# A change to a kernel

A Trainium2 kernel in raw Bass. Each change is traced through the code before it is run; then its result is given, and at the end why.

## The inputs

From the reference program:

~~~python
kernel_name = 'mk_macaron_d1_jaxref_r8_d0baf5'
~~~

The reference program's inputs, by name, type and shape:

~~~text
L0_attn_x: float32 [4, 1024, 128]
L0_attn_w_q12: float32 [128, 256]
L0_attn_w_k12: float32 [128, 256]
L0_attn_w_v: float32 [128, 128]
L0_attn_lambda_q1: float32 [128]
L0_attn_lambda_k1: float32 [128]
L0_attn_lambda_q2: float32 [128]
L0_attn_lambda_k2: float32 [128]
L0_ffn_Wr: float32 [8, 128]
L0_ffn_br: float32 [8]
L0_ffn_W1: float32 [8, 512, 128]
L0_ffn_b1: float32 [8, 512]
L0_ffn_W2: float32 [8, 128, 512]
L0_ffn_b2: float32 [8, 128]
L0_ffn_gamma: float32 [128]
L0_ffn_beta: float32 [128]
~~~

## The kernel

This version passes the check below. Parts that the changes do not touch are left out, as marked.

~~~python
import concourse.bass as bass
from concourse import mybir
import itertools
from contextlib import ExitStack
F32 = mybir.dt.float32
F32R = mybir.dt.float32r
I32 = mybir.dt.int32
ALU = mybir.AluOpType
ACT = mybir.ActivationFunctionType
AX_X = mybir.AxisListType.X
PE, DVE, ACTE = mybir.EngineType.PE, mybir.EngineType.DVE, mybir.EngineType.Activation
P = 128
class Steps:
    def __init__(self, eng, sem):
        self.eng, self.sem, self.n = eng, sem, 0
    def then(self, ins):
        ins.then_inc(self.sem, 1)
        self.n += 1
        self.eng.wait_ge(self.sem, self.n)
def macaron_kernel(nc, x_in, w_q12, w_k12, w_v, lq1, lk1, lq2, lk2, Wr, br, W1, b1, W2, b2, gamma, beta, out):
    BATCHES, S, D = x_in.shape
    E, F, _ = W1.shape
    TB = S // P
    NT = BATCHES * TB
    N = BATCHES * S
    FC = F // P
    PAIRS = 2 * TB
    GB = BATCHES // 2
    GN = GB * S
# ... lines 30 to 34 left out
    EPS = 1e-5
# ... lines 36 to 38 left out
    QG = 4
# ... lines 40 to 42 left out
    results = nc.dram_tensor("results", [2 * N, D], F32).ap()
    ctx = ExitStack()
    with ctx:
        def sb(name, cols, dt=F32, parts=P):
            return ctx.enter_context(nc.sbuf_tensor(name, [parts, cols], dt))
        def sem(name):
            return ctx.enter_context(nc.semaphore(name))
# ... lines 50 to 53 left out
        tgt = sb("tgt", NT * D)
# ... lines 55 to 57 left out
        gammab, betab = sb("gammab", D), sb("betab", D)
        brb = sb("brb", E)
        wrT = sb("wrT", E)
        wr = tgt[0:E, 0:D]
        b1r = tgt[0:E * FC, 6 * D:7 * D]
# ... lines 63 to 66 left out
        nhalf = sb("nhalf", TB)
        st_x, st_r = sb("st_x", TB * 6), sb("st_r", TB * 6)
        LN = 4
        mvs, rss, nms = sb("mv", LN * TB * 2), sb("rs", LN * TB), sb("nm", LN * TB)
# ... lines 71 to 112 left out
        cmp1, after, found = zb[:, 0:E * GT], lent(PAIRS * E), lent(PAIRS)
# ... lines 114 to 117 left out
        zs = [zb, xmh[:, :].bitcast(F32), xml[:, :].bitcast(F32), scratch[:, 0:PAIRS * D]]
        sums = [sum_r, xn[0], xn[1], scratch[:, 5 * S + (2 * TB * QG - TB) * P:]]
# ... lines 120 to 123 left out
        ss, so = sb("ss", TB), sb("so", TB)
        (router_loaded, router_ready, w_loaded, small_loaded, masks_made, pool_step, dve_step, wT_ps, w1_sb, w2_sb, wr_ps,
         lam_in, lam_ps, lam_exp, ln_stats, ln_rstd, rows_ready, rows_copied, tgtT_ps, tgtT_sb, logits_ps, lg_read,
         gap_ready, gap_exp, cnt_ready, prefix_ps, slots_ready, table_ready, pads_sent,
         xT_ps, xT_sb, hT_ps, hT_sb, y_ps, y_sb,
         z_used, xn_ready, xnT_ps, xnTh_sb, xnTl_sb, qkT_ps, qkT_sb, M_ps, M_sb, xm_ps, xmh_sb, xml_sb,
         s_ps, nb_ready, p_ready, diff_ready, dT_ps, dT_sb, oT_ps, oT_sb, o_ps, values_added, beta_added,
         ss_ready, so_ready, weighted, scaled, x_done, stored) = (sem(n) for n in (
            "router_loaded", "router_ready", "w_loaded", "small_loaded", "masks_made", "pool_step", "dve_step", "wT_ps",
            "w1_sb", "w2_sb", "wr_ps", "lam_in", "lam_ps", "lam_exp", "ln_stats", "ln_rstd", "rows_ready",
            "rows_copied", "tgtT_ps", "tgtT_sb", "logits_ps", "lg_read", "gap_ready", "gap_exp", "cnt_ready",
            "prefix_ps", "slots_ready", "table_ready", "pads_sent", "xT_ps", "xT_sb",
            "hT_ps", "hT_sb", "y_ps", "y_sb", "z_used", "xn_ready",
            "xnT_ps", "xnTh_sb", "xnTl_sb", "qkT_ps", "qkT_sb", "M_ps", "M_sb", "xm_ps", "xmh_sb", "xml_sb",
# ... lines 138 to 143 stand in the diff
        x_loaded = [sem(f"x_loaded{b}") for b in range(BATCHES)]
        xt_loaded = [sem(f"xt_loaded{r}") for r in range(RING)]
        rows_sent = [sem(f"rows_sent{par}") for par in range(2)]
        went_by = sem("went_by")
        z_loaded = [sem(f"z_loaded{h}") for h in range(2)]
        y_sent = [sem(f"y_sent{r}") for r in range(RING)]
        y_written = [sem(f"y_written{r}") for r in range(RING)]
        x_v = x_in.rearrange("b (p j) d -> b p (j d)", p=P)
        out_v = out.rearrange("b (p j) d -> b p (j d)", p=P)
        results_v = results.rearrange("(b p j) d -> b p (j d)", p=P, b=BATCHES)
        row_places = [t.rearrange("p (j k r) -> p j k r", j=TB, k=2)
                      for t in (rowbuf[:, 0:TB * 2 * ROW], rowbuf[:, TB * 2 * ROW:], more_rows[:, 0:TB * 2 * ROW], more_rows[:, TB * 2 * ROW:])]
        def rows_bank(a):
            return 6 if a < BATCHES else 7
# ... lines 158 to 171 left out
        mv = [mvs[:, i * 2 * TB:(i + 1) * 2 * TB].rearrange("p (j c) -> p j c", c=2) for i in range(LN)]
        rs, nm = ([t[:, i * TB:(i + 1) * TB] for i in range(LN)] for t in (rss, nms))
# ... lines 174 to 182 left out
        def over_experts(t):
            return t[:, :].unsqueeze(2).broadcast_to([P, TB, E])
        def over_tiles(t):
            return t[:, :].unsqueeze(2).broadcast_to([P, E, TB])
# ... lines 187 to 208 left out
        def halves_of(tiles):
            return range(tiles * TB // 2, (tiles + 1) * TB // 2)
        def choose_tile(b):
            return 0 if b == BATCHES - 1 else 2
        def wait_apart(eng, *waits):
            for sem, v in waits:
                eng.wait_ge(sem, v)
# ... lines 216 to 218 left out
        def _(sp):
            for b in range(BATCHES):
                sp.dma_start(x[:, b * TB * D:(b + 1) * TB * D], x_v[b]).then_inc(x_loaded[b], 16)
            sp.dma_start(raw1.rearrange("f (g d) -> f g d", d=D), W1.rearrange("e (c f) d -> f (e c) d", f=P)).then_inc(w_loaded, 16)
            sp.dma_start(raw2.rearrange("d (e f) -> d e f", e=E), W2.rearrange("e d f -> d e f")).then_inc(w_loaded, 16)
            sp.dma_start(qkw[:, 0:2 * D], w_q12).then_inc(small_loaded, 16)
            sp.dma_start(qkw[:, 2 * D:4 * D], w_k12).then_inc(small_loaded, 16)
            sp.dma_start(wv[:, :], w_v).then_inc(small_loaded, 16)
            for i, l in enumerate((lq1, lk1, lq2, lk2)):
                sp.dma_start(lamv[:, i:i + 1], l.rearrange("(d a) -> d a", a=1)).then_inc(small_loaded, 16)
            sp.dma_start(gammab[:, :], gamma.partition_broadcast(P)).then_inc(small_loaded, 16)
            sp.dma_start(betab[:, :], beta.partition_broadcast(P)).then_inc(small_loaded, 16)
            sp.dma_start(blocks_v[:, :, B2_AT:BLOCK], b2.partition_broadcast(P)).then_inc(small_loaded, 16)
            sp.wait_ge(masks_made, 1)
            for g in range(2):
                sp.dma_start(rows[g][E * REGION:, :], padrows[:, :]).then_inc(pads_sent, 16)
            def pad(g, e):
                at = sp.value_load(carry_i[0:1, g * E + e:g * E + e + 1], min_val=0, max_val=E * REGION)
                sp.dma_start(rows[g][bass.ds(at, P), :], padrows[:, :]).then_inc(pads_sent, 16)
            def group_ready(p, g):
                sp.wait_ge(table_ready, 2 * p + g + 1)
                sp.wait_ge(pads_sent, 16 * (2 + E * (2 * p + g + 1)))
                for par in range(2):
                    sp.wait_ge(rows_sent[par], 16 * PAIRS * (2 * p + g + 1))
            def load(p, s):
                T, g = SLOTS * p + s, s // GSLOTS
                r = T % RING
                at = sp.value_load(row_of[0:1, s:s + 1], min_val=0, max_val=E * REGION)
                if T >= RING:
                    wait_apart(sp, (xT_ps, T - RING + 1))
                if T >= RING and p:
                    wait_apart(sp, y_gone(T))
                sp.dma_start(xt[:, r * ROW:(r + 1) * ROW], rows[g][bass.ds(at, P), :]).then_inc(xt_loaded[r], 16)
            def write_y(s):
                r = s % RING
                wait_apart(sp, (y_sb, s + 1))
                sp.dma_start(yrows[s // GSLOTS][s % GSLOTS * P:(s % GSLOTS + 1) * P, :], ys[:, r * D:(r + 1) * D]).then_inc(y_written[r], 16)
            def all_sent(g):
                for r in range(RING):
                    sp.wait_ge(y_sent[r], sent(SLOTS + GSLOTS * (g + 1), r) - sent(SLOTS, r))
            def pads(p, g):
                sp.wait_ge(counts_ready, 2 * p + g + 1)
# ... lines 261 to 264 left out
            sp.wait_ge(wT_ps, 2 * E)
# ... lines 266 to 275 left out
            pads(1, 0)
            group_ready(1, 0)
            sp.wait_ge(dT_ps, TB * BATCHES)
            sp.wait_ge(ss_ready, GROUPS * (BATCHES - 1) + 1)
            for s in range(SLOTS):
                if s == 30:
                    sp.wait_ge(counts_ready, 4)
                if 30 <= s < 30 + E:
                    pad(1, s - 30)
                if s == GSLOTS:
                    group_ready(1, 1)
                load(1, s)
                if s == GSLOTS + RING - 1:
                    all_sent(0)
                    for b in range(GB):
# ... lines 291 to 301 stand in the diff
            pool.memset(ident[:, :], 0.0)
            pool.memset(upper[:, :], 1.0)
            pool.memset(ones[:, :], 1.0)
            pool.memset(nhalf[:, :], -0.5)
            pool.memset(onesE[:, :], 1.0)
            pool.memset(padrows[:, :], 0.0)
            pool.memset(segm[:, :], 1.0)
            pool.iota(dest[:, :], [[2 * S, BATCHES], [2, TB], [1, 2]], base=0, channel_multiplier=2 * TB)
            pool.iota(base[:, :], [[REGION, E]], base=0, channel_multiplier=0, allow_small_or_imprecise_dtypes=True)
            pool.iota(first[:, :], [[-1, E], [0, TB]], base=E, channel_multiplier=0, allow_small_or_imprecise_dtypes=True)
            pool.iota(tile128[:, :], [[P, GT]], base=0, channel_multiplier=0, allow_small_or_imprecise_dtypes=True)
            steps.then(pool.iota(sidx[:, :], [[1, GSLOTS]], base=0, channel_multiplier=0, allow_small_or_imprecise_dtypes=True))
            pool.affine_select(out=ident[:, :], in_=ident[:, :], compare_op=ALU.not_equal, fill=1.0, base=0,
                               pattern=[[-1, P]], channel_multiplier=1)
            pool.affine_select(out=upper[:, :], in_=upper[:, :], compare_op=ALU.is_gt, fill=0.0, base=0,
                               pattern=[[1, P]], channel_multiplier=-1)
            pool.iota(padrows[:, D:ROW].bitcast(I32), [[0, 1]], base=2 * N, channel_multiplier=1)
# ... lines 319 to 330 stand in the diff
                for i in pieces:
                    j, k = i // 2, i % 2
                    pool.indirect_dma_start(rows[b // GB], bass.IndirectOffsetOnAxis(slot_v[:, b, j, k:k + 1], 0),
                                            rows_of(p, b)[:, j, k, :], None).then_inc(rows_sent[b % 2], 16)
            def gather(b, pieces):
                for i in pieces:
                    j, k = i // 2, i % 2
                    if i == 0:
                        wait_apart(pool, (found_rows, b + 1))
                    if i % TB == 0 and b:
                        wait_apart(pool, (z_used, 2 * b + i // TB - 1))
                    pool.indirect_dma_start(zb[:, i * D:(i + 1) * D], None, yrows[b // GB],
                                            bass.IndirectOffsetOnAxis(slot[:, b * PAIRS + i:b * PAIRS + i + 1], 0)).then_inc(z_loaded[i // TB], 16)
            def all_written(g):
                for r in range(RING):
# ... lines 346 to 353 left out
            def value_scale(b, g):
                pool.wait_ge(ss_ready, GROUPS * b + g + 1)
                part = slice(g * QG, (g + 1) * QG)
                steps.then(pool.tensor_scalar(so[:, part], ss[:, part], OUT_GAIN / D, OUT_GAIN * EPS, ALU.mult, ALU.add))
                steps.then(pool.tensor_tensor(so[:, part], so[:, part], nhalf[:, 0:QG], ALU.pow))
                pool.tensor_tensor(so[:, part], so[:, part], r1[:, part], ALU.mult).then_inc(so_ready, 1)
            for b in range(BATCHES):
                rstd(b)
            for b in range(GB):
                scatter(0, b)
            for s in range(SLOTS):
                wait_apart(pool, (y_sb, s + 1))
                if s < 2 * PAIRS:
                    scatter(0, GB + s // PAIRS, range(s % PAIRS, s % PAIRS + 1))
# ... lines 368 to 372 left out
                if s in (MERGE_AT + 12, MERGE_AT + 22):
                    rstd(BATCHES + (s - MERGE_AT - 12) // 10)
            all_written(1)
            n = BATCHES + 2
            for b in range(BATCHES):
# ... lines 378 to 380 left out
                if after:
                    rstd(n)
                    n += 1
                if last:
                    value_scale(b - 1, 1)
                    rstd(n)
                    n += 1
                if after:
                    if b < 2:
                        gather(b + 2, range(4))
                    rstd(n)
# ... lines 392 to 395 left out
                    scatter(1, b - 2, range(10))
                if b == BATCHES - 1:
                    scatter(1, b - 2)
                value_scale(b, 0)
            assert n == 4 * BATCHES - 1
            scatter(1, BATCHES - 2, range(6))
            value_scale(BATCHES - 1, 1)
            scatter(1, BATCHES - 2, range(6, 12))
            rstd(n)
            scatter(1, BATCHES - 2, range(12, PAIRS))
            for s in range(SLOTS):
                send(s)
                if ROWS_AT <= s < ROWS_AT + TB:
                    i = 2 * (s - ROWS_AT)
# ... lines 410 to 417 stand in the diff
            act.dma_start(b1r, b1.rearrange("e (c f) -> (e c) f", f=P)).then_inc(router_loaded, 16)
            act.dma_start(brb[:, :], br.partition_broadcast(P)).then_inc(router_loaded, 16)
            def weights(experts):
                for g in experts:
                    act.wait_ge(wT_ps, 2 * g + 1)
                    act.activation(blocks_v[:, g, 0:F], bank(g % 2), ACT.Copy).then_inc(w1_sb, 1)
            def normalise(dst, src, n, tiles=range(TB)):
                act.wait_ge(ln_rstd, n + 1)
                for j in tiles:
                    ins = act.activation(dst(j), src[:, j * D:(j + 1) * D], ACT.Identity, scale=rs[n % LN][:, j:j + 1], bias=nm[n % LN][:, j:j + 1])
                return ins
            def make_rows(p, b, n, tiles=range(TB)):
                if p:
                    act.wait_ge(rows_sent[b % 2], 16 * PAIRS * (BATCHES // 2 + b // 2))
                ins = normalise(lambda j: rows_of(p, b)[:, j, 0, 0:D], x[:, b * TB * D:(b + 1) * TB * D], n, tiles)
                if tiles[-1] == TB - 1:
                    ins.then_inc(rows_ready, 1)
            def make_xn(b, n, tiles=range(TB)):
                ins = normalise(lambda j: xn[b % 2][:, j * D:(j + 1) * D], x[:, b * TB * D:(b + 1) * TB * D], n, tiles)
                if tiles[-1] == TB - 1:
                    ins.then_inc(xn_ready, 1)
            def copy_rows(p, b):
# ... lines 440 to 442 left out
                act.activation(tgt[:, b * TB * D:(b + 1) * TB * D].rearrange("p (j d) -> p j d", j=TB), rb, ACT.Copy).then_inc(rows_copied, 1)
# ... lines 444 to 497 left out
            def attention(b, n):
# ... lines 499 to 511 left out
                for i in range(TB):
# ... lines 513 to 519 left out
                    if i == TB - 1:
# ... lines 521 to 527 left out
                        if after:
                            make_xn(b + 1, n + after + last, halves_of(1))
# ... lines 530 to 543 left out
                    if after and i in (2, 3):
                        ins = normalise(lambda j: sum_r[:, j * D:(j + 1) * D], sum_r, n, halves_of(i - 2))
                        if i == 3:
                            ins.then_inc(scaled, 1)
                    if last and after and i in (4, 5):
                        make_rows(1, b - 1, n + after, halves_of(i - 4))
                    if last and not after and i == 4:
                        make_rows(1, b - 1, n)
                    if after and i == 6:
                        make_xn(b + 1, n + after + last, halves_of(0))
                if after:
                    copy_xm(b + 1)
                    squares(b, 0)
                else:
                    o_copy(b, 0)
                    gap(a)
                    squares(b, 0)
                    copy_rows(1, b - 1)
                if last and after:
                    copy_tgtT(a, 1)
                dT_copy(b, TB - 2)
# ... lines 565 to 578 stand in the diff
                for i in range(2):
                    copy_tgtT(BATCHES * p + b, i)
                copy_rows(p, b)
            act.wait_ge(masks_made, 1)
            act.activation(ss[:, :], nhalf[:, :], ACT.Identity)
            act.wait_ge(wr_ps, 1)
            for b in range(BATCHES):
                turned_rows(0, b, b)
                gap(b)
                if b == 0:
                    weights(range(E))
                if b == 1:
                    act.wait_ge(lam_ps, 1)
                    act.activation(lame[:, :], bank(5, 0, 2), ACT.Exp).then_inc(lam_exp, 1)
            n = BATCHES + 1
# ... lines 594 to 606 left out
            for s in range(-2, SLOTS):
# ... lines 608 to 612 left out
                if s in (STATS_AT + 6, STATS_AT + 7):
                    j = 4 * (s - STATS_AT - 6)
                    make_rows(1, b, n, range(j, j + 4))
                if s in (TURN_AT, TURN_AT + 2):
                    copy_tgtT(a, (s - TURN_AT) // 2)
                if s == TURN_AT + 3:
                    copy_rows(1, b)
                if s == CHOOSE_AT + 3:
                    gap(a)
                if s == GSLOTS - 1:
                    act.wait_ge(table_ready, 4)
                for f in range(GB):
                    weight = s - LAST_AT - 4 * f
                    if 0 <= weight < 4:
                        weigh(f, range(2 * weight, 2 * weight + 2))
# ... lines 628 to 636 stand in the diff
                pe.matmul(o, ah, bh, start=True, stop=False)
                pe.matmul(o, ah, bl, start=False, stop=False)
                return pe.matmul(o, al, bh, start=False, stop=True)
            def router_weights():
                pe.wait_ge(masks_made, 1)
                pe.wait_ge(router_loaded, 48)
                pe.transpose(bank(4, 0, E), wr[:, :], ident[0:E, 0:E])
                pe.transpose(bank(4, E, E + E * FC), b1r, ident[0:E * FC, 0:E * FC]).then_inc(wr_ps, 1)
            def weights(experts):
                pe.wait_ge(w_loaded, 32)
                for g in experts:
                    if g >= 2:
                        pe.wait_ge(w1_sb, g - 1)
                        pe.wait_ge(w2_sb, g - 1)
                    for c in range(FC):
# ... lines 652 to 721 left out
            def multiply_M(b):
                pe.wait_ge(xnTh_sb, b + 1)
                pe.wait_ge(xnTl_sb, b + 1)
                for m in range(4):
                    if b:
                        pe.wait_ge(p_ready, 2 * TB * b - 1 + m // 2)
                    c, h = slice((m // 2) * D, (m // 2 + 1) * D), slice((m % 2) * 512, (m % 2 + 1) * 512)
                    three(bank(m), Mh[:, c], Ml[:, c], xnTh[:, h], xnTl[:, h]).then_inc(xm_ps, 1)
            def scores(b, i):
                for m in range(2):
                    if i:
                        pe.wait_ge(p_ready, 2 * (TB * b + i) + m - 1)
                    for h in range(2):
# ... lines 735 to 737 left out
                        c, k = slice(m * S + i * P, m * S + (i + 1) * P), slice(h * 512, (h + 1) * 512)
# ... lines 739 to 862 left out
        def _(dve):
# ... lines 864 to 870 left out
            def small_weights():
                dve.wait_ge(small_loaded, 16 * N_SMALL)
                dve.tensor_scalar(gammab[:, :], gammab[:, :], 0.5, None, ALU.mult)
                dve.tensor_scalar(betab[:, :], betab[:, :], 0.5, None, ALU.mult)
                dve.tensor_tensor(lamp[:, 0:1], lamv[:, 0:1], lamv[:, 1:2], ALU.mult)
                dve.tensor_tensor(lamp[:, 1:2], lamv[:, 2:3], lamv[:, 3:4], ALU.mult).then_inc(lam_in, 1)
# ... lines 877 to 880 left out
            def minus_lambda():
                dve.wait_ge(lam_exp, 1)
                steps.then(dve.tensor_tensor(nlam[:, :], lame[:, 1:2], lame[:, 0:1], ALU.subtract))
                steps.then(dve.tensor_scalar(nlam[:, :], nlam[:, :], -LAMBDA_INIT, None, ALU.add))
            def linked(ins):
                ins.then_inc(dve_step, 1)
                steps.n += 1
                wait_apart(dve, (dve_step, steps.n))
            def tile_stats(st, src, tiles=range(TB)):
                for j in tiles:
                    ins = dve.bn_stats(st[:, j * 6:(j + 1) * 6], src(j))
                return ins
            def batch_stats(st, n):
                for j in range(TB):
                    ins = dve.bn_aggr(mv[n % LN][:, j, :], st[:, j * 6:(j + 1) * 6])
                ins.then_inc(ln_stats, 1)
# ... lines 897 to 900 left out
            def x_stats(b, n):
                if n:
                    dve.wait_ge(ln_stats, n)
                linked(tile_stats(st_x, x_tile(b)))
                batch_stats(st_x, n)
            def read_logits(a):
                dve.wait_ge(logits_ps, a + 1)
                dve.tensor_tensor(by_expert(lg), bank(7, 0, G).rearrange("p (e t) -> p e t", e=E), over_tiles(brb), ALU.add).then_inc(lg_read, 1)
            def choose(a):
                dve.wait_ge(lg_read, a + 1)
                for m, oh in ((m1, oh1), (m2, oh2)):
# ... lines 912 to 914 left out
                    steps.then(dve.tensor_tensor(eq[:, :], eq[:, :], first[:, :], ALU.mult))
# ... lines 916 to 918 left out
                    if oh is oh1:
                        steps.then(dve.scalar_tensor_tensor(lg[:, :], oh1[:, :], -3.0e38, lg[:, :], ALU.mult, ALU.add))
                        yield
                dve.tensor_tensor(cnt[:, :], oh1[:, :], oh2[:, :], ALU.add).then_inc(cnt_ready, 1)
                dve.tensor_tensor(ex[:, :], m2[:, :], m1[:, :], ALU.subtract).then_inc(gap_ready, 1)
                yield
            def place(a, b):
# ... lines 926 to 930 left out
                steps.then(dve.tensor_scalar(den[:, :], ex[:, :], 1.0, None, ALU.add))
# ... lines 932 to 934 left out
                dve.tensor_tensor(w[:, :, 1], ex[:, :], den[:, :], ALU.mult)
# ... lines 936 to 938 left out
                steps.then(dve.tensor_tensor_scan(run[:, :], segm[:, :], totals, 0.0, ALU.mult, ALU.add))
                steps.then(dve.tensor_tensor(pos[:, :], run[:, :], totals, ALU.subtract))
                yield
                steps.then(dve.tensor_tensor(pos[:, :], pos[:, :], bank(7, 0, G), ALU.add))
                steps.then(dve.tensor_tensor(by_expert(pos), by_expert(pos), over_tiles(carry), ALU.add))
                yield
                steps.then(dve.tensor_tensor(carry[:, :], carry[:, :], by_expert(run)[:, :, TB - 1], ALU.add))
                sf = slotf[:, b * PAIRS:(b + 1) * PAIRS]
                sv = sf.rearrange("p (t k) -> p t k", k=2)
                for k, oh in enumerate((oh1, oh2)):
                    steps.then(dve.tensor_tensor(eq[:, :], oh[:, :], pos[:, :], ALU.mult))
                    steps.then(dve.tensor_reduce(sv[:, :, k], by_tile(eq), AX_X, ALU.add))
# ... lines 951 to 953 left out
            def at_once(pieces):
                for _ in pieces:
                    pass
            def route(p, b):
                read_logits(BATCHES * p + b)
                at_once(choose(BATCHES * p + b))
                at_once(place(BATCHES * p + b, b))
            def table(g):
                mine = slice(g * GSLOTS, (g + 1) * GSLOTS)
# ... lines 963 to 966 left out
                steps.then(dve.tensor_tensor(c1, carry[:, :].unsqueeze(2).broadcast_to([P, E, GT]),
                                             tile128[:, :].unsqueeze(1).broadcast_to([P, E, GT]), ALU.is_gt))
                steps.then(dve.tensor_reduce(ntile[:, :], c1, AX_X, ALU.add))
                dve.tensor_scalar(shift[:, g * E:(g + 1) * E], ntile[:, :], float(P), float(REGION), ALU.mult, ALU.subtract)
                steps.then(dve.tensor_tensor_scan(tend[:, :], onesE[:, :], ntile[0:1, :], 0.0, ALU.mult, ALU.add))
                yield
                c2 = cmp2[:, :].rearrange("p (s e) -> p s e", e=E)
                steps.then(dve.tensor_tensor(c2, sidx[:, :].unsqueeze(2).broadcast_to([1, GSLOTS, E]),
                                             tend[:, :].unsqueeze(1).broadcast_to([1, GSLOTS, E]), ALU.is_ge))
                steps.then(dve.tensor_reduce(eidf[:, :], c2, AX_X, ALU.add))
                yield
                steps.then(dve.tensor_tensor(c2, c2, ntile[0:1, :].unsqueeze(1).broadcast_to([1, GSLOTS, E]), ALU.mult))
                steps.then(dve.tensor_reduce(offf[:, :], c2, AX_X, ALU.add))
                yield
                steps.then(dve.tensor_tensor(offf[:, :], sidx[:, :], offf[:, :], ALU.subtract))
                steps.then(dve.tensor_scalar(offf[:, :], offf[:, :], float(P), None, ALU.mult))
                yield
                steps.then(dve.scalar_tensor_tensor(roff[:, :], eidf[:, :], float(REGION), offf[:, :], ALU.mult, ALU.add))
                dve.tensor_scalar(row_of[:, mine], roff[:, :], float(E * REGION), None, ALU.min)
                steps.then(dve.tensor_scalar(block_at[:, mine], eidf[:, :], float(E - 1), float(BLOCK), ALU.min, ALU.mult))
                dve.tensor_copy(carry[:, :], base[:, :]).then_inc(table_ready, 1)
                yield
            def find(b):
                mine = slotf[:, b * PAIRS:(b + 1) * PAIRS]
                past = after.rearrange("p (i e) -> p i e", e=E)[:, :, 1:E]
                steps.then(dve.tensor_tensor(past, mine.unsqueeze(2).broadcast_to([P, PAIRS, E - 1]),
                                             base[:, 1:E].unsqueeze(1).broadcast_to([P, PAIRS, E - 1]), ALU.is_ge))
                yield
                g = b // GB
                steps.then(dve.tensor_tensor(past, past, shift[:, g * E:(g + 1) * E - 1].unsqueeze(1).broadcast_to([P, PAIRS, E - 1]), ALU.mult))
                yield
                steps.then(dve.tensor_reduce(found[:, :], past, AX_X, ALU.add))
                yield
                dve.wait_ge(rows_sent[b % 2], 16 * PAIRS * (b // GB + 1))
                dve.tensor_tensor(slot[:, b * PAIRS:(b + 1) * PAIRS], found[:, :], mine, ALU.add).then_inc(found_rows, 1)
# ... lines 1002 to 1008 left out
            def relu_rest(T, at):
# ... lines 1010 to 1012 left out
                for c in range(FC // 2, FC):
                    ins = dve.tensor_scalar(hT_of(T, c), hT_at(T, c), blocks[:, B1_AT + c:][:, bass.ds(at, 1)], 0.0, ALU.add, ALU.max)
                ins.then_inc(hT_sb, 1)
            def add_b2(T, at):
# ... lines 1017 to 1020 left out
                dve.tensor_tensor(ys[:, r * D:(r + 1) * D], y_at(T), blocks[:, B2_AT:][:, bass.ds(at, D)], ALU.add).then_inc(y_sb, 1)
# ... lines 1022 to 1034 left out
            def first_result(b, tiles, z, r):
                for j in tiles:
                    c = (b * TB + j) * D
                    ins = dve.scalar_tensor_tensor(r[:, j * D:(j + 1) * D], z[:, 2 * j * D:(2 * j + 1) * D], w(b, j, 0), tgt[:, c:c + D], ALU.mult, ALU.add)
                return ins
            def second_result(b, tiles, z, r):
                for j in tiles:
                    rj = r[:, j * D:(j + 1) * D]
                    ins = dve.scalar_tensor_tensor(rj, z[:, (2 * j + 1) * D:(2 * j + 2) * D], w(b, j, 1), rj, ALU.mult, ALU.add)
                return ins
            def columns(b, piece, pieces):
                n = TB * D // pieces
                return slice(b * TB * D + piece * n, b * TB * D + (piece + 1) * n)
            def add_beta(p, b):
                dve.wait_ge(rows_ready, BATCHES * p + b + 1)
                for q in range(2):
                    xq = x[:, columns(b, q, 2)].rearrange("p (j d) -> p j d", d=D)
                    ins = dve.tensor_tensor(xq, xq, betab[:, :].unsqueeze(1).broadcast_to([P, TB // 2, D]), ALU.add)
# ... lines 1053 to 1055 left out
            def gain(r):
                for q in range(2):
                    rq = r[:, columns(0, q, 2)].rearrange("p (j d) -> p j d", d=D)
                    steps.then(dve.tensor_tensor(rq, rq, gammab[:, :].unsqueeze(1).broadcast_to([P, TB // 2, D]), ALU.mult))
                    yield
            def merge_add(b):
                dve.wait_ge(scaled, b)
                at_once(gain(sum_r))
                dve.wait_ge(beta_added, b + 1)
                for q in range(2):
                    c = columns(b, q, 2)
                    ins = dve.tensor_tensor(x[:, c], x[:, c], sum_r[:, columns(0, q, 2)], ALU.add)
                steps.then(ins)
            def merge_tiles(b, tiles):
                h = tiles[0] * 2 // TB
                dve.wait_ge(z_loaded[h], 16 * TB * (b + 1))
                steps.then(first_result(b, tiles, zb, sum_r))
                second_result(b, tiles, zb, sum_r).then_inc(z_used, 1)
                dve.wait_ge(z_used, 2 * b + h + 1)
                return tile_stats(st_r, sum_tile, tiles)
            def center(n, r, tiles=range(TB)):
                dve.wait_ge(ln_stats, n + 1)
                for j in tiles:
                    rj = r[:, j * D:(j + 1) * D]
                    ins = dve.scalar_tensor_tensor(rj, rj, mv[n % LN][:, j, 0:1], gammab[:, :], ALU.subtract, ALU.mult)
                steps.then(ins)
            def add_centered(b, n, r, tiles=range(TB)):
                dve.wait_ge(ln_rstd, n + 1)
                for j in tiles:
                    xj = x_tile(b)(j)
                    ins = dve.scalar_tensor_tensor(xj, r[:, j * D:(j + 1) * D], rs[n % LN][:, j:j + 1], xj, ALU.mult, ALU.add)
                return ins
            def first_merge(n):
                pairs = [range(j, j + 2) for j in range(0, TB, 2)]
                for h in range(2):
# ... lines 1091 to 1095 left out
                    for t in half:
                        ins = second_result(0, t, zb, sum_r)
# ... lines 1098 to 1101 left out
                    for t in half:
                        ins = tile_stats(st_r, sum_tile, t)
                        if t is pairs[-1]:
                            linked(ins)
                        yield
                batch_stats(st_r, n)
                yield
                for t in pairs:
                    center(n, sum_r, t)
                    yield
                for t in pairs:
                    steps.then(add_centered(0, n, sum_r, t))
                    yield
                for t in pairs:
                    ins = tile_stats(st_x, x_tile(0), t)
                    if t is pairs[-1]:
                        linked(ins)
# ... lines 1119 to 1121 left out
            def last_route(n):
# ... lines 1123 to 1125 left out
                for t in (range(0, TB // 2), range(TB // 2, TB)):
                    ins = tile_stats(st_x, x_tile(b), t)
                    if t[-1] == TB - 1:
                        linked(ins)
                    yield
                batch_stats(st_x, n)
                yield
            def last_sums(b, n):
                pairs = [range(j, j + 2) for j in range(0, TB, 2)]
                dve.wait_ge(weighted, b + 1)
                for q in range(2):
                    steps.then(dve.tensor_tensor(sums[b][:, columns(0, q, 2)], sums[b][:, columns(0, q, 2)], tgt[:, columns(b, q, 2)], ALU.add))
                    yield
                for t in pairs:
                    steps.then(second_result(b, t, zs[b], sums[b]))
                    yield
                dve.wait_ge(ln_stats, n)
                for t in pairs:
                    ins = tile_stats(st_r, lambda j: sums[b][:, j * D:(j + 1) * D], t)
                    if t is pairs[-1]:
                        linked(ins)
# ... lines 1147 to 1152 stand in the diff
                for q in range(2):
                    c = columns(b, q, 2)
                    ins = dve.tensor_tensor(x[:, c], x[:, c], sums[b][:, columns(0, q, 2)], ALU.add)
                    if q:
                        ins.then_inc(x_done, 1)
                    yield
            def xnT_rest(b):
                dve.wait_ge(xnTh_sb, b + 1)
                dve.tensor_tensor(xnTl[:, :], banks[:, 4 * 512:6 * 512], xnTh[:, :].bitcast(F32), ALU.subtract).then_inc(xnTl_sb, 1)
            def xm_rest(b):
                for m in range(4):
                    h = slice(m * 512, (m + 1) * 512)
                    dve.wait_ge(xmh_sb, 4 * b + m + 1)
                    dve.tensor_tensor(xml[:, h], bank(m), xmh[:, h].bitcast(F32), ALU.subtract).then_inc(xml_sb, 1)
            def add_values(b, g):
                dve.wait_ge(so_ready, GROUPS * b + g + 1)
                for q in range(QG):
                    i = g * QG + q
                    xi = x_tile(b)(i)
                    ins = dve.scalar_tensor_tensor(xi, bank(values_bank(b, g), q * P, (q + 1) * P), so[:, i:i + 1], xi, ALU.mult, ALU.add)
                ins.then_inc(values_added, 1)
                dve.wait_ge(values_added, GROUPS * b + g + 1)
            def attention(b, n):
                def maxima(i):
                    for m in range(2):
                        c = slice(2 * i + m, 2 * i + m + 1)
                        dve.wait_ge(s_ps, 2 * (TB * b + i) + m + 1)
                        dve.tensor_reduce(nb[:, c], banks[:, 2 * m * 512:(2 * m + 2) * 512], AX_X, ALU.max, negate=True).then_inc(nb_ready, 1)
                def difference(i):
                    c = slice(i, i + 1)
# ... lines 1183 to 1186 left out
                    steps.then(dve.tensor_scalar(cc[:, c], l1[:, c], r2[:, c], nlam[:, 0:1], ALU.mult, ALU.mult))
                    pp = p1[(TB * b + i) % 3]
                    dve.scalar_tensor_tensor(pp, p2[i % 2], cc[:, c], pp, ALU.mult, ALU.add).then_inc(diff_ready, 1)
                last, after = b > 0, b < BATCHES - 1
                a = BATCHES + b - 1
                for i in range(TB):
# ... lines 1193 to 1197 left out
                    if not after and i == TB - 1:
                        read_logits(a)
                        at_once(choose(a))
# ... lines 1201 to 1204 left out
                    if after and i == 0:
                        merge_tiles(b + 1, halves_of(0))
                    if after and i == 1:
                        linked(merge_tiles(b + 1, halves_of(1)))
                        batch_stats(st_r, n)
                        n += 1
                    if b > 1 and i == choose_tile(b):
                        at_once(choose(a - 1))
# ... lines 1213 to 1216 left out
                    if b > 1 and i == choose_tile(b) + 2:
                        at_once(place(a - 1, b - 2))
                    if b == BATCHES - 1 and i == 4:
                        at_once(table(0))
# ... lines 1221 to 1227 left out
                if not after:
                    at_once(place(a, b - 1))
# ... lines 1230 to 1238 left out
            for b in range(BATCHES):
# ... lines 1240 to 1243 left out
                if b == 1:
                    at_once(table(0))
# ... lines 1246 to 1248 left out
            at_once(table(1))
            dve.wait_ge(M_ps, 1)
            steps.then(dve.tensor_scalar(Mh[:, :], bank(3, 0, 2 * D), SCALE, None, ALU.mult))
            dve.scalar_tensor_tensor(Ml[:, :], bank(3, 0, 2 * D), SCALE, Mh[:, :].bitcast(F32), ALU.mult, ALU.subtract).then_inc(M_sb, 1)
# ... lines 1253 to 1257 left out
            for s in range(-2, SLOTS + 1):
                step(0, s)
                for g in range(GB):
                    if FIND_AT[g] <= s < FIND_AT[g] + 4 * GB:
                        next(finding[GB * g + (s - FIND_AT[g]) // 4])
                if BETA_AT <= s < BETA_AT + 2 * BATCHES:
                    next(first_betas)
                for _ in range(MERGING.get(s - MERGE_AT, 0)):
                    next(merging, None)
            at_once(merging)
            xnT_rest(0)
            xm_rest(0)
            n += 2
            for b in range(BATCHES):
                n = attention(b, n)
# ... lines 1273 to 1280 stand in the diff
                    next(routing, None)
                if s == TURN_AT + 3:
                    read_logits(a)
                if CHOOSE_AT <= s < CHOOSE_AT + 3:
                    next(choosing, None)
                    next(choosing, None)
                if CHOOSE_AT + 4 <= s < CHOOSE_AT + 7:
                    next(placing, None)
                    next(placing, None)
                if CHOOSE_AT + 7 <= s < CHOOSE_AT + 13:
                    next(tabling, None)
                for f in range(GB):
                    if LAST_AT + 5 + LAST_BY * f <= s < LAST_AT + 16 + LAST_BY * f:
                        next(ending[f], None)
                    if LAST_AT + 20 + LAST_BY * f <= s < LAST_AT + 24 + LAST_BY * f:
                        next(adding[f], None)
                if GSLOTS - 8 <= s < GSLOTS - 8 + 2 * BATCHES:
# ... lines 1298 to 1308 stand in the diff
_OUTS = [((4, 1024, 128), 'float32')]
def kernel(**inputs):
    import numpy as _np
    import concourse.bacc as _bacc
    from concourse import mybir as _mybir
    from concourse.bass_utils import run_bass_kernel_spmd as _run
    nc = _bacc.Bacc("TRN2", target_bir_lowering=False, num_devices=1)
    arrays, args = {}, []
    for name in _INS:
        a = _np.ascontiguousarray(inputs[name])
        arrays[f"in_{name}_dram"] = a
        args.append(nc.dram_tensor(f"in_{name}_dram", a.shape, _mybir.dt.from_np(a.dtype), kind="ExternalInput").ap())
    for i, (shape, dtype) in enumerate(_OUTS):
        dt = _mybir.dt.from_np(_np.dtype(dtype))
        args.append(nc.dram_tensor(f"out_{i}_dram", shape, dt, kind="ExternalOutput").ap())
# ... lines 1324 to 1326 left out
~~~

## The check

Each version is built for the chip and then run in the instruction-level simulator with its race detector on. The run must end, and the outputs must be finite and agree with the reference within bounds. A version can fail by a data race, a semaphore race, a deadlock, NaN or inf, wrong values, a read of memory that it has not written, or a refusal by the build. The simulator fills memory that was never written with NaN and refuses most reads of bytes that still belong to an earlier tile.

## Change 1, to the kernel above

~~~diff
--- before.py
+++ after.py
@@ -138,6 +138,7 @@
             "s_ps", "nb_ready", "p_ready", "diff_ready", "dT_ps", "dT_sb", "oT_ps", "oT_sb", "o_ps",
             "values_added", "beta_added", "ss_ready", "so_ready", "weighted", "scaled", "x_done", "stored"))
         zs_loaded = [sem(f"zs_loaded{b}") for b in range(BATCHES)]
+        zs_rest = [sem(f"zs_rest{b}") for b in range(GB, BATCHES)]
         counts_ready = sem("counts_ready")
         found_rows = sem("found_rows")
         hT_first, w1_first, w1_rest = sem("hT_first"), sem("w1_first"), sem("w1_rest")
@@ -291,11 +292,17 @@
                         sp.dma_start(zs[b][:, :], results_v[b]).then_inc(zs_loaded[b], 16)
             all_sent(1)
             for b in range(GB, BATCHES):
-                sp.dma_start(zs[b][:, :], results_v[b]).then_inc(zs_loaded[b], 16)
-            for b in range(BATCHES):
+                for h in range(2):
+                    c = slice(h * TB * D, (h + 1) * TB * D)
+                    sp.dma_start(zs[b][:, c], results_v[b][:, c]).then_inc((zs_loaded[b], zs_rest[b - GB])[h], 16)
+            for b in range(GB):
                 sp.wait_ge(x_done, b + 1)
                 sp.dma_start(out_v[b], x[:, b * TB * D:(b + 1) * TB * D]).then_inc(stored, 16)
-            sp.wait_ge(stored, 16 * BATCHES)
+            for i in range(2 * GB):
+                sp.wait_ge(x_done, GB + i + 1)
+                c = slice(i % 2 * TB * D // 2, (i % 2 + 1) * TB * D // 2)
+                sp.dma_start(out_v[GB + i // 2][:, c], x[:, (GB + i // 2) * TB * D:][:, c]).then_inc(stored, 16)
+            sp.wait_ge(stored, 16 * 3 * GB)
         @block.gpsimd
         def _(pool):
             steps = Steps(pool, pool_step)
@@ -319,12 +326,14 @@
             steps.then(pool.affine_select(out=by_expert(segm), in_=by_expert(segm), compare_op=ALU.not_equal, fill=0.0, base=0,
                                           pattern=[[0, E], [1, TB]], channel_multiplier=0))
             pool.nop().then_inc(masks_made, 1)
-            def rstd(n):
+            def rstd(n, tiles=range(TB)):
+                c = slice(tiles[0], tiles[-1] + 1)
+                rs_n, nm_n = rs[n % LN][:, c], nm[n % LN][:, c]
                 wait_apart(pool, (ln_stats, n + 1))
-                steps.then(pool.tensor_scalar(rs[n % LN], mv[n % LN][:, :, 1], EPS, 0.0, ALU.add, ALU.add))
-                steps.then(pool.tensor_tensor(rs[n % LN], rs[n % LN], nhalf[:, :], ALU.pow))
-                steps.then(pool.tensor_tensor(nm[n % LN], mv[n % LN][:, :, 0], rs[n % LN], ALU.mult))
-                pool.tensor_scalar(nm[n % LN], nm[n % LN], -1.0, 0.0, ALU.mult, ALU.add).then_inc(ln_rstd, 1)
+                steps.then(pool.tensor_scalar(rs_n, mv[n % LN][:, c, 1], EPS, 0.0, ALU.add, ALU.add))
+                steps.then(pool.tensor_tensor(rs_n, rs_n, nhalf[:, c], ALU.pow))
+                steps.then(pool.tensor_tensor(nm_n, mv[n % LN][:, c, 0], rs_n, ALU.mult))
+                pool.tensor_scalar(nm_n, nm_n, -1.0, 0.0, ALU.mult, ALU.add).then_inc(ln_rstd, 1)
             def scatter(p, b, pieces=range(2 * TB)):
                 if pieces[0] == 0:
                     wait_apart(pool, (slots_ready, BATCHES * p + b + 1), (rows_copied, BATCHES * p + b + 1))
@@ -410,8 +419,8 @@
                     scatter(1, BATCHES - 1, range(i, i + 2))
                 if s in (LAST_AT + 15, LAST_AT + LAST_BY + 15):
                     rstd(4 * BATCHES + (s - LAST_AT - 15) // LAST_BY)
-            rstd(4 * BATCHES + 2)
-            rstd(4 * BATCHES + 3)
+            for i in range(2 * GB):
+                rstd(4 * BATCHES + GB + i, halves_of(i % 2))
         @block.scalar
         def _(act):
             act.dma_start(wr[:, :], Wr).then_inc(router_loaded, 16)
@@ -565,14 +574,17 @@
                 return n + 2 * after + last
             def weigh(f, tiles):
                 act.wait_ge(zs_loaded[f], 16)
+                if f >= GB and tiles[0]:
+                    act.wait_ge(zs_rest[f - GB], 16)
                 for j in tiles:
                     c = (f * TB + j) * 2
                     ins = act.activation(sums[f][:, j * D:(j + 1) * D], zs[f][:, 2 * j * D:(2 * j + 1) * D], ACT.Copy, scale=wts[:, c:c + 1])
-                if tiles[-1] == TB - 1:
+                if tiles[-1] == TB - 1 or f >= GB:
                     ins.then_inc(weighted, 1)
             def rescale(f, tiles):
-                ins = normalise(lambda j: sums[f][:, j * D:(j + 1) * D], sums[f], 4 * BATCHES + f, tiles)
-                if tiles[-1] == TB - 1:
+                n = 4 * BATCHES + (f if f < GB else 2 * f - GB + tiles[0] * 2 // TB)
+                ins = normalise(lambda j: sums[f][:, j * D:(j + 1) * D], sums[f], n, tiles)
+                if tiles[-1] == TB - 1 or f >= GB:
                     ins.then_inc(scaled, 1)
             def turned_rows(p, b, n):
                 make_rows(p, b, n)
@@ -628,9 +640,13 @@
                     scale = s - LAST_AT - 18 - LAST_BY * f
                     if 0 <= scale < 2:
                         rescale(f, range(4 * scale, 4 * scale + 4))
-            for f in range(GB, BATCHES):
-                weigh(f, range(TB))
-            rescale(2, range(TB))
+            weigh(2, halves_of(0))
+            weigh(2, halves_of(1))
+            weigh(3, halves_of(0))
+            rescale(2, halves_of(0))
+            weigh(3, halves_of(1))
+            rescale(2, halves_of(1))
+            rescale(3, halves_of(0))
         @block.tensor
         def _(pe):
             def three(o, ah, al, bh, bl):
@@ -1147,6 +1163,23 @@
                     yield
                 batch_stats(st_r, n)
                 yield
+            def half_sums(b, h, n):
+                tiles = halves_of(h)
+                c = columns(0, h, 2)
+                dve.wait_ge(weighted, GB + 2 * (b - GB) + h + 1)
+                steps.then(dve.tensor_tensor(sums[b][:, c], sums[b][:, c], tgt[:, columns(b, h, 2)], ALU.add))
+                steps.then(second_result(b, tiles, zs[b], sums[b]))
+                dve.wait_ge(ln_stats, n)
+                linked(tile_stats(st_r, lambda j: sums[b][:, j * D:(j + 1) * D], tiles))
+                for j in tiles:
+                    ins = dve.bn_aggr(mv[n % LN][:, j, :], st_r[:, j * 6:(j + 1) * 6])
+                ins.then_inc(ln_stats, 1)
+            def half_add(b, h):
+                r, xb = sums[b][:, columns(0, h, 2)], x[:, columns(b, h, 2)]
+                dve.wait_ge(scaled, BATCHES + GB + 2 * (b - GB) + h)
+                rq = r.rearrange("p (j d) -> p j d", d=D)
+                steps.then(dve.tensor_tensor(rq, rq, gammab[:, :].unsqueeze(1).broadcast_to([P, TB // 2, D]), ALU.mult))
+                dve.tensor_tensor(xb, xb, r, ALU.add).then_inc(x_done, 1)
             def last_add(b):
                 dve.wait_ge(scaled, BATCHES + b)
                 yield from gain(sums[b])
@@ -1273,8 +1306,8 @@
             a = 2 * BATCHES - 1
             routing = last_route(n)
             choosing, placing, tabling = choose(a), place(a, BATCHES - 1), table(1)
-            ending = [last_sums(b, n + 1 + b) for b in range(BATCHES)]
-            adding = [last_add(b) for b in range(BATCHES)]
+            ending = [last_sums(b, n + 1 + b) for b in range(GB)]
+            adding = [last_add(b) for b in range(GB)]
             for s in range(-2, SLOTS + 1):
                 step(1, s)
                 if s >= STATS_AT:
@@ -1298,11 +1331,16 @@
                     next(last_betas)
             for f in range(GB):
                 at_once(adding[f])
-            at_once(ending[2])
-            at_once(ending[3])
-            center(n + BATCHES, sums[BATCHES - 1])
-            at_once(adding[2])
-            add_centered(BATCHES - 1, n + BATCHES, sums[BATCHES - 1]).then_inc(x_done, 1)
+            n += GB + 1
+            half_sums(2, 0, n)
+            half_sums(2, 1, n + 1)
+            half_sums(3, 0, n + 2)
+            half_add(2, 0)
+            half_sums(3, 1, n + 3)
+            half_add(2, 1)
+            center(n + 3, sums[3], halves_of(1))
+            half_add(3, 0)
+            add_centered(3, n + 3, sums[3], halves_of(1)).then_inc(x_done, 1)
 _INS = ['L0_attn_x', 'L0_attn_w_q12', 'L0_attn_w_k12', 'L0_attn_w_v', 'L0_attn_lambda_q1', 'L0_attn_lambda_k1',
         'L0_attn_lambda_q2', 'L0_attn_lambda_k2', 'L0_ffn_Wr', 'L0_ffn_br', 'L0_ffn_W1', 'L0_ffn_b1', 'L0_ffn_W2',
         'L0_ffn_b2', 'L0_ffn_gamma', 'L0_ffn_beta']
~~~

### Trace

1. The diff, hunk by hunk.
 - Two semaphores `zs_rest`, for batches 2 and 3.
 - SP: loads of `zs[2]`, `zs[3]` split into two column halves; stores of batches 2 and 3 split in two; final `stored` wait is 16 * 3 * GB.
 - Pool: `rstd` takes a tile range; two whole tail calls become four half calls, n = 18..21.
 - ACT: `weigh` waits on `zs_rest` and increments `weighted` per half for f >= 2; `rescale` picks n per half and increments `scaled` per half; tail order changed.
 - DVE: new `half_sums`, `half_add`.
 - DVE: `ending` and `adding` cover only batches 0 and 1.
 - DVE tail: eight calls plus a half `center` and half `add_centered`.

2. Shapes. BATCHES = 4, S = 1024, D = 128, so TB = 8, PAIRS = 16, GB = 2. `results` has 8192 rows, so `results_v[b]` is [128, 2048]. Load half h is columns 0:1024 or 1024:2048. Tile j reads columns 2jD to (2j+2)D; tiles 0..3 end at 1024, so a half load covers exactly the tiles of `halves_of(h)`. Stores take 0:512 and 512:1024 of a 1024-wide batch, matching `columns(b, h, 2)`. `x[:, (GB + i // 2) * TB * D:][:, c]` starts at 2048 for i = 0, 1 and 3072 for i = 2, 3. All in bounds.

3. Can ACT read the second half before it lands? `weigh(2, halves_of(1))` has tiles[0] = 4, so it waits both `zs_loaded[2]` and `zs_rest[0]` at 16. The index f - GB is 0 or 1. Each semaphore receives one DMA's 16; the Trainium skill's DMA page says the full 16 means all data landed, so two in-flight halves sharing one semaphore would have been the danger. They have separate ones. DVE reads the odd columns of `zs[b]` in `second_result`, but only after `weighted`, which ACT raises after those waits. Closed.

4. `weighted` counts. Batches 0 and 1 give 1 and 2, since f < GB increments only at tiles[-1] = 7. The tail gives weigh(2,0) = 3, weigh(2,1) = 4, weigh(3,0) = 5, weigh(3,1) = 6. `half_sums` waits `GB + 2 * (b - GB) + h + 1`: 3, 4, 5, 6. Agrees.

5. What is n in the DVE tail? The old text ran `last_sums(b, n + 1 + b)` while ACT used `4 * BATCHES + f`; so n + 1 = 16 and n = 15. `n += GB + 1` gives 18. The four `half_sums` use 18, 19, 20, 21. Pool's `rstd(4 * BATCHES + GB + i, halves_of(i % 2))` is 18 half 0, 19 half 1, 20 half 0, 21 half 1. ACT `rescale`: f = 2 gives 16 + 2 + h, f = 3 gives 16 + 4 + h. All three engines pair the same n with the same half, so `mv` and `rs` entries read are the ones written. `half_sums` waits `ln_stats` n and leaves n + 1, which `rstd` awaits.

6. `scaled` counts. `last_add(0)` waits 4, so three increments precede it, from attention with `after` for b = 0..2. Batches 0 and 1 make 4 and 5. The tail makes rescale(2,0) = 6, rescale(2,1) = 7, rescale(3,0) = 8. `half_add` waits 6 + 2(b - 2) + h: 6, 7, 8. Agrees.

7. Do the statistics slots now collide? LN = 4; n = 20 lands on slot 0 (used by 16), 21 on slot 1 (used by 17).
 - `mv[0]`: DVE writes at `half_sums(3, 0)`. Pool's `rstd(16)` read it; ACT's `rescale(0)` waited `ln_rstd` 17, raised by the last op of `rstd(16)`, and DVE waited `scaled` 4 in `last_add(0)`, drained by `at_once(adding[f])` before the tail. Ordered. `mv[1]` likewise by `scaled` 5.
 - `rs[0]`, `nm[0]`: Pool writes them in `rstd(20)` after `ln_stats` 21, which DVE raises after `last_add(0)` saw `scaled` 4, hence after the ACT read. Slot 1 follows by `scaled` 5.
 - Slots 2 and 3 hold 18 and 19, as before the change.
 Closed.

8. `st_r` reuse. `half_sums(3, 0)` overwrites tiles 0..3 of `st_r`, last read by the `bn_aggr` of `half_sums(2, 0)`. It waits `ln_stats` 20, reached when `half_sums(2, 1)`'s aggregate completed, behind the earlier one on the strict FIFO. The first half call waits 18, so batch 1's aggregate is done. `bn_stats` to `bn_aggr` is fenced by `linked`.

9. In-place work on `sums`. DVE: tgt add (`steps.then`), `second_result` (`steps.then`), statistics (`linked`), then `ln_stats`; Pool `rstd`; ACT `normalise`; `scaled`; DVE gamma multiply. Each handover has its semaphore. ACT weighing half 1 while DVE handles half 0 touches disjoint columns. For batch 3 half 1, `center` is DVE work after its own `linked` statistics and touches columns 512:1024, while ACT's `rescale(3, halves_of(0))` touches 0:512. `half_add` multiplies by gamma once; `center` does likewise once for half 1. No half is scaled twice.

10. Deadlock. ACT: w20, w21, w30, r20, w31, r21, r30. DVE: s20, s21, s30, a20, s31, a21, center, a30, add_centered. s30 needs w30, which stands before r20: no cycle. a20 needs r20, which needs Pool's `rstd(18)`, which needs s20. s31 needs w31 behind r20, already satisfiable. a21 needs r21, `rstd(19)`, s21. `center` needs `ln_stats` 22 from s31. a30 needs r30, `rstd(20)`, s30. `add_centered` needs `ln_rstd` 22 from `rstd(21)`. Everything points backwards.

11. Stores. `x_done` is 2 after batches 0 and 1, then a20 = 3, a21 = 4, a30 = 5, add_centered = 6. SP waits 3, 4, 5, 6 and sends (2,0), (2,1), (3,0), (3,1): the same halves. All increments come from one in-order engine. `stored` gets 2 + 4 = 6 DMAs, 96 = 16 * 3 * 2. Later DVE writes to `x` hit columns other than those being sent. Beta in `x` was added on DVE long before, with step waits in between.

12. Operands. `mv[n % LN][:, c, 1]` is a [P, 4] view with step 2; `nhalf` is 8 wide, and c is 0:4 or 4:8. With the default range c is 0:8, the old operands. Pool touches SBUF only. `halves_of` is defined ahead of the blocks. In `half_add`, r viewed as j = 4 matches the gammab broadcast [P, 4, D]. The named semaphores number 64 plus roughly 18 and 3 * RING; RING's value is left out, but two more should fit for a small ring.

13. Forecast: no fault found. The riskiest new access is Pool and DVE reusing statistics slots 0 and 1 for n = 20 and 21; it is closed by `dve.wait_ge(scaled, BATCHES + b)` in `last_add`, drained before the tail. All counts agree, so the version should pass.

Verdict before the run: it passes the check (chance of passing: 93 in 100).

### Result

The version passed the check. It also gave the right result on a Trainium2 chip.

## Why change 1 passed

A near version failed with a semaphore race:

~~~text
SemaphoreRace: Activation (I-9976) waits for semaphore $166 zs_loaded2 >= 16, which can be met by SP (I-3430) (incremented it to 16) and also by SP (I-3431) (incremented it to 32): on hardware the wait may pass after either.
~~~

From that version to this one:

~~~diff
--- before.py
+++ after.py
@@ -139,4 +139,5 @@
             "values_added", "beta_added", "ss_ready", "so_ready", "weighted", "scaled", "x_done", "stored"))
         zs_loaded = [sem(f"zs_loaded{b}") for b in range(BATCHES)]
+        zs_rest = [sem(f"zs_rest{b}") for b in range(GB, BATCHES)]
         counts_ready = sem("counts_ready")
         found_rows = sem("found_rows")
@@ -294,5 +295,5 @@
                 for h in range(2):
                     c = slice(h * TB * D, (h + 1) * TB * D)
-                    sp.dma_start(zs[b][:, c], results_v[b][:, c]).then_inc(zs_loaded[b], 16)
+                    sp.dma_start(zs[b][:, c], results_v[b][:, c]).then_inc((zs_loaded[b], zs_rest[b - GB])[h], 16)
             for b in range(GB):
                 sp.wait_ge(x_done, b + 1)
@@ -573,5 +574,7 @@
                 return n + 2 * after + last
             def weigh(f, tiles):
-                act.wait_ge(zs_loaded[f], 16 if tiles[-1] < TB // 2 or f < GB else 32)
+                act.wait_ge(zs_loaded[f], 16)
+                if f >= GB and tiles[0]:
+                    act.wait_ge(zs_rest[f - GB], 16)
                 for j in tiles:
                     c = (f * TB + j) * 2
~~~

The easiest place to break is the split load of `zs[2]` and `zs[3]`. SP issues two DMAs per batch with no wait between them. Here `.then_inc((zs_loaded[b], zs_rest[b - GB])[h], 16)` gives each half its own semaphore. ACT's `weigh` waits `zs_loaded[f]` at 16 for either half, and `zs_rest[f - GB]` at 16 as well when `tiles[0]` is 4. Each semaphore receives one increment of 16, so each wait has only one increment that can meet it.

The near version sent both halves to `zs_loaded[b]` and waited 16 for the first half, 32 for the second. The message names that wait: Activation (I-9976) on `zs_loaded2 >= 16`, which SP (I-3430) meets at 16 and SP (I-3431) at 32.

The message states the fault: either of two increments can meet the wait, and the second is ordered neither after the wait nor after the first. The Trainium skill's page "DMA: Bandwidth & Descriptors" gives the chip's reason. SDMA engines finish independently, so the later DMA's early +1s can fill the count before the earlier data has landed; it asks for one semaphore per in-flight slot. By that page the near version could read stale columns on a chip (not run).

The trace in hindsight. Step 3 decided it: it named two in-flight halves sharing one semaphore as the danger and closed it with the separate `zs_loaded` and `zs_rest` waits. The near version's message is that danger. Recounted: the 16s in step 3, the `weighted` waits 3 to 6 in step 4, and 64 plus 18 plus 3 * RING semaphores in step 12 all hold. Step 1 has one false count: it gives the DVE tail eight calls besides the half `center` and half `add_centered`, but the diff prints seven, four `half_sums` and three `half_add`. Step 10 lists all nine correctly, so nothing later rests on the slip. Step 12 left the semaphore total open because RING is left out; the build that ran settles that it fits. Step 11's beta ordering rested partly on left-out lines; the clean simulator run and the right chip result raised no fault there.

To carry over. When one DMA load is split into two issued with no wait between them, and some consumer waits for one half alone, check that each half increments its own semaphore and that each consumer waits on the semaphore of every half it reads, or on a signal that another engine raises after those waits.
